# Attention, layer norms and a top-2 mixture of experts

A Trainium2 kernel in raw Bass, and a series of changes to it. Each change is traced through the code, then its result is given.

The kernel normalises 128 batches of 64 tokens, attends to a context under a causal mask, routes each batch to two of eight experts, and normalises the sum. Each engine runs its own program inside one block, and only semaphores order the programs against one another. In the attention phase `steps(i)` covers eight score tiles, with scores, softmax, transpose, value product, projection and second norm of different tiles overlapped on the PSUM banks. In the expert phase the sync queue and Pool gather four batches per half block from `ZT` into `XR`, which lies over `PP[:, 0, :]`. The scalar engine rounds them into `XGH`, Pool subtracts to get `XGL`, and the tensor engine multiplies both parts by the expert's weights.

## The inputs

The reference program's inputs, by name, type and shape:

~~~text
x: float32 [128, 64, 128]
ctx_1024: float32 [128, 64, 128]
L0_xattn_Wq: float32 [128, 128]
L0_xattn_Wk: float32 [128, 128]
L0_xattn_Wv: float32 [128, 128]
L0_xattn_Wo: float32 [128, 128]
L0_ffn_W1: float32 [8, 128, 512]
L0_ffn_b1: float32 [8, 512]
L0_ffn_W2: float32 [8, 512, 128]
L0_ffn_b2: float32 [8, 128]
L0_ffn_Wr: float32 [128, 8]
L0_ffn_br: float32 [8]
L0_ffn_gamma: float32 [128]
L0_ffn_beta: float32 [128]
~~~

## The kernel

This version passes the check below. Parts that the changes do not touch are left out, as marked.

~~~python
from contextlib import ExitStack
import numpy as np
import concourse.bass as bass
from concourse import mybir
F32 = mybir.dt.float32
F32R = mybir.dt.float32r
BF16 = mybir.dt.bfloat16
I32 = mybir.dt.int32
ALU = mybir.AluOpType
ACT = mybir.ActivationFunctionType
AX = mybir.AxisListType
NB, S, D = 128, 64, 128
H, HD = 16, 8
E, F = 8, 512
FC = F // 128
SCALE = HD ** -0.5
EPS = 1e-5
MASKED = -1e30
NT = NB // 2
NP = NT // 2
GB = 8
HALF = GB // 2 * S
MAXBLK = (2 * NB + (GB - 1) * E) // GB
SLOTS = (MAXBLK + 1) * GB
NOBATCH = NB
def ge(eng, sem, n):
    if isinstance(n, int) and n <= 0:
        return
    eng.wait_ge(sem, n)
LOGIT, EXPW, PROB, TIE, CAND, PICK1, REST, PICK2, CWR, SEL, POS, SLOT = range(12)
def settle(eng, sem):
    eng.wait_ge(sem, 1)
def build(nc, x, ctxT, wq, wk, wv, wo, w1, b1, w2, b2, wr, br, gamma, beta, out):
    es = ExitStack()
    with es:
        def sb(name, shape, dt=F32):
            return es.enter_context(nc.sbuf_tensor(name, shape, dt))
        def sem(name):
            return es.enter_context(nc.semaphore(name))
        X = sb("x_res", [128, NT, D])
        ZT = sb("zT", [128, (NB + GB) * S])
        YT = sb("yT", [128, (NB + GB) * S])
# ... lines 43 to 46 left out
        WR = sb("wr", [128, E])
        BR = sb("br", [128, E])
        GAM = sb("gamma_bc", [128, D])
        BET = sb("beta_bc", [128, D])
        WQ = sb("wq", [128, D])
        WK = sb("wk", [128, D])
        WV = sb("wv", [128, 2, D // 2])
        WO = sb("wo", [128, D])
        WOZ = sb("wo_half", [128, 2, D])
# ... lines 56 to 69 left out
        IOT = sb("iota_int", [128, SLOTS], I32)
        bcol = sb("batch_minus_filler", [128, 2])
        CT = sb("ctxT_pair", [128, 2, 256])
        XN = sb("xn", [128, 2, D])
        XK = sb("xnT_and_kT", [128, 512])
        QR = sb("q_by_row_group", [128, 2, 4, 4, S])
        KM = sb("k_by_head", [128, 2, 4, 4, S])
        VM = sb("v_blocks", [128, 2, 4, 8, 2, HD])
        SS = sb("scores_shifted", [128, 2, 512])
        PP = sb("probs", [128, 4, 512])
        PT = sb("probsT", [128, 2, 512])
        AT = sb("attnT", [128, 2, 2, 128])
        MX = sb("row_max", [128, 2, 8])
        SM = sb("row_sum", [128, 2, 8])
        RC = sb("row_sum_recip", [128, 2, 8])
# ... lines 85 to 92 left out
        ZZ = sb("z_pair", [128, 2, D])
        ZS = sb("z_sums", [128, NB])
        RL = sb("router", [128, 12, E])
        RV = sb("router_cols", [128, 17])
        CWT = sb("combine_T", [E, 128 + 24])
        NE1 = sb("expert_counts", [E, 4])
        NEI = sb("expert_counts_int", [E, 2], I32)
        NEB = sb("expert_blocks_bc", [E, 128])
        STI = sb("block_starts_int", [128, E + 1], I32)
        IDX = sb("slot_batch_int", [1, SLOTS], I32)
        OH = PP[:, 2:4, 0:SLOTS]
        OHF = PP[:, 1, 0:SLOTS]
        CW = sb("slot_weight", [128, SLOTS])
        XR = PP[:, 0:1, :].rearrange("p a (h t) -> p (a h) t", h=2)
        XGH = sb("gather_hi", [128, 2, HALF], F32R)
        XGL = sb("gather_lo", [128, 2, HALF], F32R)
# ... lines 109 to 113 left out
        G = QR[:, :, :, :, :].rearrange("p a b c d -> p (a b c d)").rearrange("p (h c t) -> p h c t", h=2, c=FC)
        GH = sb("gelu_hi", [128, 2, FC, HALF], F32R)
        GL = sb("gelu_lo", [128, 2, FC, HALF], F32R)
# ... lines 117 to 120 left out
        CWX = [SS[:, 0, :], SS[:, 1, :], PT[:, 0, :], PT[:, 1, :]]
        YN = KM[:, :, :, :, :].rearrange("p a b c d -> p (a b c d)").rearrange("p (k m d) -> p k m d", k=4, m=4)
        bank = [es.enter_context(nc.psum_tensor(f"bank{n}", [128, 512], F32)) for n in range(8)]
# ... lines 124 to 164 left out
        def expert_bounds(engine, e2):
            return load_values(engine, STI[0:1, bass.ds(2 * e2, 3)], 0, MAXBLK)
        def half_batches(engine, g, half):
            return load_values(engine, IDX[0:1, bass.ds(8 * g + 4 * half, 4)], 0, NB + GB - 1,
                               "a batch or filler by the one-hots")
        def hidden_bank(half, c):
            return bank[c if half == 0 else (4, 5, 0, 1)[c]]
        @block.sync
        def _(sp):
            def load_expert(w1e, w2e, par):
                sp.dma_start(W1R[:, par, :], w1e).then_inc(d_ex[par], 16)
                sp.dma_start(W2R[:, par, :].rearrange("p (c d) -> p c d", d=D),
                             w2e.rearrange("(c p) d -> p c d", p=128)).then_inc(d_ex[par], 16)
            def gather(g):
                for half in range(2):
                    b = half_batches(mybir.EngineType.SP, g, half)
                    sp.wait_ge(g_lo, 2 * g + (half + 1))
                    for k in range(3):
                        sp.dma_start(XR[:, half, S * k:S * k + S],
                                     ZT[:, bass.ds(b[k] * S, S)]).then_inc(d_xr[half], 16)
            def gather_experts(e2, more):
                bounds = expert_bounds(mybir.EngineType.SP, e2)
                for par in range(2):
                    with sp.Fori(bounds[par], bounds[par + 1]) as g:
                        gather(g)
                    if not more and par == 0:
                        sp.wait_ge(v_w, E - 1)
                        load_expert(w1[0], w2[0], 0)
                    elif more:
                        settle(sp, v_setup)
                        sp.wait_ge(v_w, 2 * e2 + (par + 1))
                        load_expert(w1[bass.ds(2 * e2 + (par + 2), 1)].rearrange("o p f -> (o p) f"),
                                    w2[bass.ds(2 * e2 + (par + 2), 1)].rearrange("o f d -> (o f) d"), par)
                return bounds[2]
# ... lines 199 to 210 left out
            sp.dma_start(X[:, 4:8, :], xv[:, 4:8, :]).then_inc(d_x, 16)
            sp.wait_ge(g_const, 3)
            sp.dma_start(B2A[0:E, :], b2).then_inc(d_late, 16)
            with sp.Fori(1, NP // 2 - 1) as i:
                sp.wait_ge(d_x, 16 * i + 16)
                sp.dma_start(X[:, bass.ds(i * 4 + 4, 4), :], xv[:, bass.ds(i * 4 + 4, 4), :]).then_inc(d_x, 16)
                for par in range(2):
                    sp.wait_ge(p_v, 2 * i + (par - 1))
                    sp.dma_start(CT[:, par, :], ctxT[:, bass.ds(i * 512 + par * 256, 256)]).then_inc(d_ct[par], 16)
            for par in range(2):
                sp.wait_ge(p_v, NP - 3 + par)
# ... lines 222 to 230 left out
            for k in range(4):
                sp.nop().then_inc(d_out[k], 16)
            ov = out.rearrange("(t p) d -> p t d", p=128)
            with sp.Fori(0, 4) as o:
                for k in range(4):
                    sp.wait_ge(v_out, o * 4 + (k + 1))
                    sp.dma_start(ov[:, bass.ds(o * 16 + 4 * k, 4), :], YN[:, k, :, :]).then_inc(d_out[k], 16)
            for k in range(4):
                sp.wait_ge(d_out[k], 80)
        @block.tensor
        def _(pe):
            def prep_xk(P, par):
                ge(pe, a_xn, P + 1)
                ge(pe, a_q, P)
                for k in range(2):
                    nc.tensor.transpose(J0[:, 128 * k:128 * k + 128], XN[:, k, :], ident[:, :])
                nc.tensor.matmul(J0[:, 256:512], WK[:, :], CT[:, par, :], start=True, stop=True).then_inc(p_xk, 1)
            def prep_q(P):
                ge(pe, a_xk, P + 1)
                nc.tensor.matmul(J0[:, 0:256], WQ[:, :], XK[:, 0:256], start=True, stop=True).then_inc(p_q, 1)
            def prep_v(P, par, x2_before):
                ge(pe, v_x2, x2_before)
                ge(pe, a_v, P)
                for b in range(4):
                    for j2 in range(2):
                        mm = nc.tensor.matmul(J1[64 * j2:64 * j2 + 64, 64 * b:64 * b + 64],
                                              CT[:, par, 64 * b:64 * b + 64], WV[:, j2, :], start=True, stop=True)
                mm.then_inc(p_v, 1)
            def scores(i, k):
                U, P, s, par, ps = 8 * i + k, 2 * i + k // 4, k % 4, k // 4 % 2, S_ps[k % 2]
                if s == 0:
                    ge(pe, a_q, P + 1)
                    ge(pe, g_km, P + 1)
                ge(pe, v_sub, U - 1)
                nc.tensor.matmul(ps[:, :], identb[:, :], cmask[:, :, :].rearrange("p a k -> p (a k)"),
                                 start=True, stop=False, skip_group_check=True)
                for rp in range(2):
                    mm = nc.tensor.matmul(ps[:, 256 * rp:256 * rp + 256],
                                          QR[:, par, s, 2 * rp:2 * rp + 2, :].rearrange("p a k -> p (a k)"),
                                          KM[:, par, s, :, :].rearrange("p a k -> p (a k)"),
                                          start=False, stop=True, skip_group_check=True)
                mm.then_inc(p_s, 1)
            def turn(i, k):
                U = 8 * i + k
                ge(pe, g_norm, U + 1)
                ge(pe, a_pt, U - 1)
                for b in range(4):
                    mm = nc.tensor.transpose(T_ps[k % 2][:, 128 * b:128 * b + 128],
                                             PP[:, k % 4, 128 * b:128 * b + 128], ident[:, :])
                mm.then_inc(p_t, 1)
            def attend(i, k):
                U, P, T, s, par = 8 * i + k, 2 * i + k // 4, 4 * i + k // 2, k % 4, k // 4 % 2
                if s == 0:
                    ge(pe, a_v, P + 1)
                if s % 2 == 0:
                    ge(pe, a_at, T - 1)
                ge(pe, a_pt, U + 1)
                for b in range(4):
                    mm = nc.tensor.matmul(A_ps[k // 2 % 2][32 * b:32 * b + 32, 128 * (k % 2):128 * (k % 2) + 128],
                                          VM[:, par, s, 2 * b:2 * b + 2, :, :].rearrange("p a b c -> p (a b c)"),
                                          PT[:, k % 2, 128 * b:128 * b + 128], start=True, stop=True)
                mm.then_inc(p_pv, 1)
            def project(T, t, z_before, v_before):
                ge(pe, a_at, T + 1)
                ge(pe, v_x2, T)
                ge(pe, a_zt, z_before)
                ge(pe, a_v, v_before)
                for b in range(2):
                    for r2 in range(2):
                        mm = nc.tensor.matmul(J1[64 * b:64 * b + 64, 0:D], AT[:, t, b, 64 * r2:64 * r2 + 64],
                                              WOZ[:, r2, :], start=(r2 == 0), stop=(r2 == 1))
                mm.then_inc(p_w, 1)
            def turn_z(P, x2_before):
                ge(pe, a_z, P + 1)
                ge(pe, v_x2, x2_before)
                if isinstance(P, int):
                    ge(pe, a_zt, P)
                for k in range(2):
                    mm = nc.tensor.transpose(J1[:, 128 * k:128 * k + 128], ZZ[:, k, :], ident[:, :])
                mm.then_inc(p_zt, 1)
            def steps(i):
                static = isinstance(i, int)
                for u in range(8):
                    P, U, s, h = 2 * i + u // 4, 8 * i + u, u % 4, u // 4
                    more = not static or P + 1 < NP
                    if not static or U < NB:
                        scores(i, u)
                    if not static or 0 <= U - 3 < NB:
                        turn(i, u - 3)
                    if s == 0 and more:
                        pe.wait_ge(d_ct[(h + 1) % 2], 16 * i + 16 * (h + 1))
                        prep_xk(P + 1, (h + 1) % 2)
                    if not static or 0 <= U - 4 < NB:
                        attend(i, u - 4)
                    if s == 1 and more:
                        prep_q(P + 1)
                    if s == 0 and (not static or 0 <= P - 2 < NP):
                        project(4 * i + (2 * h - 3), 1, P - 3, P + 1 if not static else min(P + 1, NP))
                    if s == 1 and (not static or 0 <= P - 3 < NP):
                        turn_z(P - 3, 4 * i + 2 * h - 2 if not static else min(2 * P - 2, NT))
                    if s == 2 and (not static or 0 <= P - 1 < NP):
                        project(4 * i + (2 * h - 2), 0, P - 2, P + 1 if not static else min(P + 1, NP))
                    if s == 3 and more:
                        prep_v(P + 1, (h + 1) % 2, 4 * i + 2 * h - 1)
            pe.wait_ge(g_const, 1)
            pe.wait_ge(d_w, 64)
            pe.wait_ge(d_ct[0], 16)
            prep_xk(0, 0)
            prep_q(0)
            prep_v(0, 0, 0)
            pe.wait_ge(g_const, 3)
            pe.wait_ge(v_setup, 4)
            steps(0)
            steps(1)
            with pe.Fori(2, NB // 8 - 1) as i:
                steps(i)
            steps(NB // 8 - 1)
            steps(NB // 8)
            turn_z(NP - 1, NT)
            pe.wait_ge(d_late, 96)
            pe.wait_ge(v_zs, NP)
            pe.wait_ge(a_q, NP)
            nc.tensor.matmul(J0[:, 0:E], ZS[:, :], WR[:, :], start=True, stop=True).then_inc(p_r, 1)
            pe.wait_ge(v_r, 2)
# ... lines 355 to 361 left out
            nc.tensor.matmul(J0[0:1, 0:SLOTS], bcol[:, 0:1], OH[:, 0, :], start=True, stop=False)
            nc.tensor.matmul(J0[0:1, 0:SLOTS], bcol[:, 1:2], OHF, start=False, stop=True).then_inc(p_r, 1)
            pe.wait_ge(v_r, 5)
            nc.tensor.matmul(J1[:, 0:SLOTS], ones[:, :], OH[:, 1, :], start=True, stop=True).then_inc(p_r, 1)
            pe.nop().then_inc(p_h, 8)
            pe.nop().then_inc(p_o, 2)
            pe.wait_ge(v_r, 7)
            pe.wait_ge(g_w0, 2)
            with pe.Fori(0, E // 2) as e2:
                bounds = expert_bounds(mybir.EngineType.PE, e2)
                for par in range(2):
                    pe.wait_ge(v_w, 2 * e2 + (par + 1))
                    pe.nop().then_inc(p_begun, 1)
                    with pe.Fori(bounds[par], bounds[par + 1]) as g:
                        for half in range(2):
                            pe.wait_ge(g_lo, 2 * g + (half + 3))
                            for c in range(FC):
                                last = 8 * g + 4 * half + c + (3 if (half, c) in ((0, 0), (0, 1), (1, 2), (1, 3)) else 1)
# ... lines 380 to 385 left out
                        for half in range(2):
                            pe.wait_ge(v_c, 8 * g + (4 * half + 4))
                            ps = bank[6 + half][:, 0:HALF]
                            for c in range(FC):
                                pe.wait_ge(g_gl if c < 2 else v_gl, 4 * g + (2 * half + c % 2 + 5))
                                cols = slice(128 * c, 128 * c + 128)
                                nc.tensor.matmul(ps, W2H[:, par, cols], GH[:, half, c, :], start=(c == 0), stop=False)
# ... lines 393 to 408 left out
        def _(act):
            def prep_v(P, par):
                act.wait_ge(p_v, P + 1)
                ge(act, p_pv, 4 * P - 4)
                for j2 in range(2):
                    rows = slice(64 * j2, 64 * j2 + 64)
                    ins = nc.scalar.activation(VM[rows, par, :, :, j2, :].rearrange("p b g d -> p (b g) d"),
                                               J1[rows, 0:256].rearrange("p (n d) -> p n d", d=HD), ACT.Copy)
                    ins.then_inc(a_vh if j2 == 0 else a_v, 1)
            def prep_xk(P):
                act.wait_ge(p_xk, P + 1)
                ge(act, g_km, P)
                ge(act, p_q, P)
                nc.scalar.activation(XK[:, :], J0[:, :], ACT.Copy).then_inc(a_xk, 1)
            def prep_q(P, par):
                act.wait_ge(p_q, P + 1)
                ge(act, p_s, 4 * P - 4)
                for r in range(4):
                    rows = slice(32 * r, 32 * r + 32)
                    nc.scalar.activation(QR[rows, par, :, r, :], J0[rows, 0:256].rearrange("p (b q) -> p b q", q=S),
                                         ACT.Copy).then_inc(a_q if r == 3 else a_qp, 1)
            def norm1(P):
                act.wait_ge(v_sh1, P + 1)
                ge(act, p_xk, P)
                for k in range(2):
                    nc.scalar.activation(XN[:, k, :], X[:, bass.ds(2 * P + k, 1), :].rearrange("p o d -> p (o d)"),
                                         ACT.Identity, bias=SH1[:, k:k + 1],
                                         scale=RS1[:, k:k + 1]).then_inc(a_xnp if k == 0 else a_xn, 1)
            def norm2(P):
                act.wait_ge(v_sh2, P + 1)
                ge(act, p_zt, P)
                for k in range(2):
                    nc.scalar.activation(ZZ[:, k, :], X[:, bass.ds(2 * P + k, 1), :].rearrange("p o d -> p (o d)"),
                                         ACT.Identity, bias=SH2[:, k:k + 1],
                                         scale=RS2[:, k:k + 1]).then_inc(a_zp if k == 0 else a_z, 1)
            def keep_z(P):
                act.wait_ge(p_zt, P + 1)
                nc.scalar.activation(ZT[:, bass.ds(P * 256, 256)], J1[:, 0:256], ACT.Copy).then_inc(a_zt, 1)
            def steps(i):
                static = isinstance(i, int)
                for u in range(8):
                    P, U, s, h = 2 * i + u // 4, 8 * i + u, u % 4, u // 4
                    more = not static or P + 1 < NP
                    if s == 0 and (not static or 1 <= P < NP):
                        prep_v(P, h)
                    if not static or 0 <= U - 1 < NB:
                        act.wait_ge(v_sub, U)
                        ge(act, p_t, U - 4)
                        nc.scalar.activation(PP[:, (u - 1) % 4, :], SS[:, (u - 1) % 2, :], ACT.Exp,
                                             scale=SCALE).then_inc(a_exp, 1)
                    if s == 1 and more:
                        prep_xk(P + 1)
                    if s == 2 and more:
                        prep_q(P + 1, (h + 1) % 2)
                    if not static or 0 <= U - 3 < NB:
                        act.wait_ge(p_t, U - 2)
                        ge(act, p_pv, U - 4)
                        nc.scalar.activation(PT[:, (u - 3) % 2, :], T_ps[(u - 3) % 2][:, :],
                                             ACT.Copy).then_inc(a_pt, 1)
                    if s == 3 and (not static or P + 2 < NP):
                        norm1(P + 2)
                    if s == 0 and (not static or 0 <= P - 3 < NP):
                        norm2(P - 3)
                    if u % 2 == 1 and (not static or 0 <= U - 5 < NB):
                        t = (u - 5) // 2 % 2
                        act.wait_ge(p_pv, U - 3)
                        ge(act, p_w, 4 * i + (u // 2 - 3))
                        nc.scalar.activation(AT[:, t, :, :].rearrange("p b q -> p (b q)"),
                                             A_ps[t][:, 0:256], ACT.Copy).then_inc(a_at, 1)
                    if s == 1 and (not static or 0 <= P - 3 < NP):
                        keep_z(P - 3)
            act.wait_ge(g_const, 1)
            nc.scalar.activation(RV[:, 16:17], eps[:, 0:1], ACT.Exp)
            norm1(0)
            prep_xk(0)
            act.wait_ge(v_setup, 2)
            prep_q(0, 0)
            act.wait_ge(v_setup, 3)
            prep_v(0, 0)
            norm1(1)
# ... lines 489 to 500 left out
            act.wait_ge(v_r, 1)
            nc.scalar.activation(RL[:, EXPW, :], RL[:, LOGIT, :], ACT.Exp, bias=RV[:, 1:2]).then_inc(a_r, 1)
            act.wait_ge(v_rt, 1)
            nc.scalar.activation(RV[:, 9:10], RV[:, 8:9], ACT.Exp).then_inc(a_r, 1)
            split_hi(1, 0)
            act.wait_ge(g_const, 6)
            act.wait_ge(a_zt, NP)
            nc.scalar.activation(YT[:, :], ZT[:, :], ACT.Copy).then_inc(a_yt, 1)
            nc.scalar.activation(RV[:, 15:16], RV[:, 8:9], ACT.Gelu)
            act.nop().then_inc(a_g, 8)
            act.wait_ge(v_r, 6)
            def gather_hi(g, half):
                act.wait_ge(d_xr[half], 48 * g + 48)
                act.wait_ge(g_xr, 2 * g + (half + 1))
                act.wait_ge(p_h, 8 * g + (4 * half + 4))
                nc.scalar.activation(XGH[:, half, :], XR[:, half, :], ACT.Copy).then_inc(a_hi, 1)
            for half in range(2):
                gather_hi(0, half)
            with act.Fori(0, E // 2) as e2:
                bounds = expert_bounds(mybir.EngineType.Activation, e2)
                for par in range(2):
                    settle(act, v_setup)
                    act.wait_ge(p_o, 2 * bounds[par] + 2)
                    split_hi(e2 + (par + 1), 1 - par)
                    act.wait_ge(v_b1, 2 * e2 + (par + 1))
                    with act.Fori(bounds[par], bounds[par + 1]) as g:
                        for half in range(2):
                            for c in range(FC):
                                ps, b1e = hidden_bank(half, c)[:, 0:HALF], B1E[:, par, c:c + 1]
                                act.wait_ge(p_h, 8 * g + (4 * half + c + 9))
                                if c == 0:
                                    act.wait_ge(p_o, 2 * g + (half + 1))
                                act.wait_ge(g_gl if c < 2 else v_gl, 4 * g + (2 * half + c % 2 + 1))
                                if c == 0:
                                    nc.scalar.activation(GH[:, half, c, :], ps, ACT.Gelu, bias=b1e).then_inc(a_gh, 1)
# ... lines 536 to 543 left out
            act.wait_ge(v_c, 8 * blocks + 8)
            act.wait_ge(g_lo, 2 * blocks + 4)
            for k in range(3):
                token_weights(k, k)
            with act.Fori(0, 4) as o:
                for k in range(4):
# ... lines 550 to 552 left out
                    for m in range(4):
                        nc.scalar.activation(YN[:, k, m, :], bank[k][:, 128 * m:128 * m + 128], ACT.Identity,
                                             bias=NB3[:, k, m:m + 1],
                                             scale=RS3[:, k, m:m + 1]).then_inc(a_yn if m == 3 else a_ynp, 1)
        @block.vector
        def _(dve):
            chain = [0]
            def link(ins):
                chain[0] += 1
                ins.then_inc(v_chain, 1)
                dve.wait_ge(v_chain, chain[0])
# ... lines 564 to 602 left out
            def steps(i):
                static = isinstance(i, int)
                for u in range(8):
                    P, U, s, h = 2 * i + u // 4, 8 * i + u, u % 4, u // 4
                    if s == 1:
                        T, slot, k2, late = 4 * i + (2 * h - 3), (2 * h + 1) % 4, 1, not static or 0 <= P - 2 < NP
                    else:
                        T, slot, k2, late = 4 * i + (2 * h - 2), (2 * h - 2) % 4, 0, not static or 0 <= P - 1 < NP
                    late = late and s % 2 == 1
                    before, now, k = not static or 0 <= U - 1 < NB, not static or U < NB, (u - 1) % 8
                    if late:
                        residual(T)
                    if now:
                        ps = S_ps[u % 2][:, :].rearrange("p (n k) -> p n k", k=S)
                        dve.wait_ge(p_s, U + 1)
                        nc.vector.reduce_max(MX[:, u % 2, :], ps, AX.X).then_inc(v_max, 1)
                    if before:
                        dve.wait_ge(a_exp, U)
                        nc.vector.reduce_sum(SM[:, k % 2, :], PP[:, k % 4, :].rearrange("p (n k) -> p n k", k=S),
                                             AX.X).then_inc(v_sum, 1)
                    if late:
                        stats2(T, k2)
                    if now:
                        dve.wait_ge(v_max, U + 1)
                        ge(dve, a_exp, U - 1)
                        nc.vector.tensor_tensor(SS[:, u % 2, :].rearrange("p (n k) -> p n k", k=S), ps,
                                                MX[:, u % 2, :].unsqueeze(2).to_broadcast([128, 8, S]),
                                                ALU.subtract).then_inc(v_sub, 1)
                    if before:
                        dve.wait_ge(v_sum, U)
                        ge(dve, g_norm, U - 2)
                        nc.vector.reciprocal(RC[:, k % 2, :], SM[:, k % 2, :]).then_inc(v_rcp, 1)
                    if late:
                        mean2(T, slot, k2)
                    if s == 0 and (not static or P + 2 < NP):
                        dve.wait_ge(d_x, 16 * i + 32)
                        stats1(P + 2)
                    if s == 2 and (not static or P + 2 < NP):
                        shift1(P + 2)
                    if s == 3 and (not static or 0 <= P - 3 < NP):
                        zsum(P - 3)
                    if s == 3 and (not static or 0 <= P - 2 < NP):
                        shift2(P - 2, h)
            dve.nop().then_inc(v_setup, 1)
            dve.wait_ge(d_x, 16)
            stats1(0)
            nc.vector.memset(QR[:, :, :, :, :], 0.0).then_inc(v_setup, 1)
            shift1(0)
            dve.wait_ge(g_const, 2)
            link(nc.vector.tensor_reduce(jmask[:, :], grp8[:, :].rearrange("p (r j) -> p j r", j=4), AX.X, ALU.add))
            link(nc.vector.tensor_reduce(r2mask[:, :], grp16[:, :].rearrange("p (a b) -> p b a", b=2), AX.X, ALU.add))
            nc.vector.memset(VM[:, :, :, :, :, :], 0.0).then_inc(v_setup, 1)
            dve.wait_ge(d_w, 64)
            link(nc.vector.tensor_scalar(WOZ[:, 0, :], WO[:, :], r2mask[:, 0:1], None, ALU.mult))
            nc.vector.tensor_scalar(WOZ[:, 1, :], WO[:, :], r2mask[:, 1:2], None, ALU.mult).then_inc(v_setup, 1)
            stats1(1)
            shift1(1)
# ... lines 660 to 662 left out
                steps(i)
            steps(NB // 8 - 1)
            steps(NB // 8)
            zsum(NP - 1)
            def pick(w, onehot, top, least):
                link(nc.vector.reduce_max(RV[:, top:top + 1], RL[:, w, :], AX.X))
                link(nc.vector.tensor_scalar(RL[:, TIE, :], RL[:, w, :], RV[:, top:top + 1], None, ALU.is_equal))
                link(nc.vector.scalar_tensor_tensor(RL[:, CAND, :], RL[:, TIE, :], -float(E), iota_e[:, :],
                                                    ALU.mult, ALU.add))
                link(nc.vector.tensor_reduce(RV[:, least:least + 1], RL[:, CAND, :], AX.X, ALU.min))
                link(nc.vector.tensor_scalar(RL[:, onehot, :], RL[:, CAND, :], RV[:, least:least + 1], None,
                                             ALU.is_equal))
            dve.wait_ge(g_const, 4)
            dve.wait_ge(p_r, 1)
            link(nc.vector.scalar_tensor_tensor(RL[:, LOGIT, :], J0[:, 0:E], 1.0 / S, BR[:, :], ALU.mult, ALU.add))
            link(nc.vector.reduce_max(RV[:, 0:1], RL[:, LOGIT, :], AX.X))
            nc.vector.tensor_scalar(RV[:, 1:2], RV[:, 0:1], -1.0, None, ALU.mult).then_inc(v_r, 1)
            dve.wait_ge(a_r, 1)
            link(nc.vector.reduce_sum(RV[:, 2:3], RL[:, EXPW, :], AX.X))
            link(nc.vector.reciprocal(RV[:, 3:4], RV[:, 2:3]))
            link(nc.vector.tensor_scalar(RL[:, PROB, :], RL[:, EXPW, :], RV[:, 3:4], None, ALU.mult))
            pick(PROB, PICK1, 4, 5)
            link(nc.vector.scalar_tensor_tensor(RL[:, REST, :], RL[:, PICK1, :], -4.0, RL[:, PROB, :],
                                                ALU.mult, ALU.add))
            pick(REST, PICK2, 6, 7)
# ... lines 688 to 691 left out
            link(nc.vector.tensor_tensor(RV[:, 12:13], RV[:, 9:10], RV[:, 11:12], ALU.mult))
            link(nc.vector.tensor_scalar(RL[:, TIE, :], RL[:, PICK1, :], RV[:, 11:12], None, ALU.mult))
            link(nc.vector.scalar_tensor_tensor(RL[:, CWR, :], RL[:, PICK2, :], RV[:, 12:13], RL[:, TIE, :],
                                                ALU.mult, ALU.add))
            nc.vector.tensor_tensor(RL[:, SEL, :], RL[:, PICK1, :], RL[:, PICK2, :], ALU.add).then_inc(v_r, 1)
            dve.wait_ge(p_r, 2)
            link(nc.vector.tensor_scalar(NEI[:, 0:1], A_ps[1][0:E, 0:1], float(GB - 1), None, ALU.add))
            link(nc.vector.tensor_scalar(NEI[:, 1:2], NEI[:, 0:1], 3, None, ALU.arith_shift_right))
            link(nc.vector.tensor_scalar(NE1[:, 0:1], NEI[:, 1:2], 1.0, None, ALU.max))
            link(nc.vector.tensor_copy(RL[:, POS, :], A_ps[0][:, 0:E]))
            link(nc.vector.tensor_copy(CWT[:, 0:128], J1[0:E, 0:128]))
            nc.vector.tensor_scalar(NEB[:, :], ones[0:E, :], NE1[:, 0:1], None, ALU.mult).then_inc(v_r, 1)
            dve.wait_ge(g_const, 5)
            dve.wait_ge(p_r, 3)
            link(nc.vector.tensor_copy(STI[:, :], J0[:, 0:E + 1]))
            link(nc.vector.scalar_tensor_tensor(RL[:, SLOT, :], J0[:, 0:E], float(GB), RL[:, POS, :],
                                                ALU.mult, ALU.add))
            for n, onehot in enumerate((PICK1, PICK2)):
                link(nc.vector.tensor_tensor(RL[:, TIE, :], RL[:, SLOT, :], RL[:, onehot, :], ALU.mult))
                link(nc.vector.reduce_sum(RV[:, 13 + n:14 + n], RL[:, TIE, :], AX.X))
                link(nc.vector.tensor_scalar(OH[:, n, :], iota_s[:, :], RV[:, 13 + n:14 + n], None, ALU.is_equal))
            link(nc.vector.tensor_scalar(CW[:, :], OH[:, 0, :], RV[:, 11:12], None, ALU.mult))
            link(nc.vector.tensor_tensor(OH[:, 0, :], OH[:, 0, :], OH[:, 1, :], ALU.add))
            nc.vector.tensor_tensor(OHF, OH[:, 0, :], iota_f[:, :], ALU.mult).then_inc(v_r, 1)
            nc.vector.scalar_tensor_tensor(OH[:, 1, :], OH[:, 1, :], RV[:, 12:13], CW[:, :],
                                           ALU.mult, ALU.add).then_inc(v_r, 1)
# ... lines 718 to 721 left out
            dve.wait_ge(p_r, 5)
            nc.vector.tensor_copy(CW[:, :], J1[:, 0:SLOTS]).then_inc(v_r, 1)
            dve.nop().then_inc(v_gl, 4)
            dve.nop().then_inc(v_c, 8)
            dve.nop().then_inc(v_w, 1)
            nc.vector.tensor_copy(B1E[:, 0, :], B1A[:, 0, :]).then_inc(v_b1, 1)
            dve.wait_ge(a_yt, 1)
            dve.wait_ge(v_r, 7)
# ... lines 730 to 761 left out
            def stats3(o, c):
                k = c % 4
                dve.wait_ge(p_y, 4 * o + (c + 1))
                for m in range(4):
                    nc.vector.bn_stats(ST3[:, k, m, :],
                                       bank[k][:, 128 * m:128 * m + 128]).then_inc(v_bn3 if m == 3 else v_bn3p, 1)
                settle(dve, v_setup)
                dve.wait_ge(v_bn3, 4 * o + (c + 1))
                for m in range(4):
                    nc.vector.bn_aggr(MV3[:, k, m, :], ST3[:, k, m, :]).then_inc(v_mv3 if m == 3 else v_mv3p, 1)
            def shift3(o, c):
                k = c % 4
# ... lines 774 to 776 left out
            def finish(o, c):
                k = c % 4
                dve.wait_ge(g_gam, 4 * o + (c + 1))
                nc.vector.tensor_tensor(YN[:, k, 3, :], YN[:, k, 3, :], GAM[:, :], ALU.mult).then_inc(v_gam, 1)
                nc.vector.tensor_tensor(YN[:, k, 0:3, :], YN[:, k, 0:3, :], X[:, bass.ds(16 * o + 4 * c, 3), :],
                                        ALU.add).then_inc(v_outp, 1)
# ... lines 783 to 801 left out
        def _(pool):
            chain = [0]
            def link(ins):
                chain[0] += 1
                ins.then_inc(g_chain, 1)
                pool.wait_ge(g_chain, chain[0])
# ... lines 808 to 822 left out
            keep(grp16[:, :], ALU.is_ge, 15, [[16, 8]], -1)
            pool.nop().then_inc(g_const, 1)
            def causal_mask():
                fill((cmask[:, :, :], 0.0), (B2A[:, :], 0.0))
                link(nc.gpsimd.tensor_copy(identb[:, :], ident[:, :]))
                for q0 in (0, 64):
                    keep(cmask[q0:q0 + 64, :, :], ALU.is_ge, 0, [[0, 8], [-1, S]], 1, MASKED)
                pool.nop().then_inc(g_const, 1)
            def rstd(mv, rs, eps_sem, rs_sem, n):
                nc.gpsimd.tensor_tensor(rs, mv, eps[:, 0:rs.shape[-1]], ALU.add).then_inc(eps_sem, 1)
                pool.wait_ge(eps_sem, n)
                nc.gpsimd.tensor_tensor(rs, rs, minus_half[:, 0:rs.shape[-1]], ALU.pow).then_inc(rs_sem, 1)
            def rstd1(P):
                pool.wait_ge(v_mv1, 2 * P + 2)
                ge(pool, a_xn, P)
                rstd(MV1[:, :, 1], RS1[:, :], g_eps1, g_rs1, P + 1)
# ... lines 839 to 842 left out
            def spread_k(P, par, batches):
                pool.wait_ge(a_xk, P + 1)
                ge(pool, p_s, 4 * P - 4)
                for b in batches:
                    ins = nc.gpsimd.tensor_tensor(KM[:, par, b, :, :],
                                                  XK[:, 256 + S * b:256 + S * b + S].unsqueeze(1)
                                                  .to_broadcast([128, 4, S]),
                                                  jmask[:, :].unsqueeze(2).to_broadcast([128, 4, S]), ALU.mult)
                    ins.then_inc(g_km if b == 3 else g_kmb, 1)
            def x_plus_beta(P, tile):
                pool.wait_ge(a_z, P + 1)
                xp = X[:, bass.ds(tile, 2), :]
                nc.gpsimd.tensor_tensor(xp, xp, BET[:, :].unsqueeze(1).to_broadcast([128, 2, D]),
                                        ALU.add).then_inc(g_xb, 1)
            def steps(i):
                static = isinstance(i, int)
                for u in range(8):
                    P, U, s, h = 2 * i + u // 4, 8 * i + u, u % 4, u // 4
                    more = not static or P + 1 < NP
                    if s in (1, 2) and more:
                        spread_k(P + 1, (h + 1) % 2, (2 * s - 2, 2 * s - 1))
                    if not static or 0 <= U - 1 < NB:
                        k = (u - 1) % 8
                        pp = PP[:, k % 4, :].rearrange("p (n k) -> p n k", k=S)
                        pool.wait_ge(v_rcp, U)
                        nc.gpsimd.tensor_tensor(pp, pp, RC[:, k % 2, :].unsqueeze(2).to_broadcast([128, 8, S]),
                                                ALU.mult).then_inc(g_norm, 1)
                    if s == 0 and (not static or 0 <= P - 4 < NP):
                        x_plus_beta(P - 4, 4 * i + (2 * h - 8))
                    if s == 1 and (not static or P + 2 < NP):
                        rstd1(P + 2)
                    if s == 2 and (not static or 0 <= P - 2 < NP):
                        rstd2(P - 2, h)
# ... lines 876 to 884 left out
            link(nc.gpsimd.iota(IOT[:, 0:1], pattern=[[0, 1]], base=-NOBATCH, channel_multiplier=1))
            link(nc.gpsimd.tensor_copy(bcol[:, 0:1], IOT[:, 0:1]))
            link(nc.gpsimd.iota(IOT[:, :], pattern=[[1, SLOTS]], base=0, channel_multiplier=0))
            link(nc.gpsimd.tensor_copy(iota_e[:, :], IOT[:, 0:E]))
            pool.nop().then_inc(g_const, 1)
            steps(1)
            with pool.Fori(2, NB // 8 - 1) as i:
                steps(i)
            steps(NB // 8 - 1)
            steps(NB // 8)
            x_plus_beta(NP - 2, NT - 4)
            x_plus_beta(NP - 1, NT - 2)
            link(nc.gpsimd.tensor_copy(iota_s[:, :], IOT[:, :]))
            link(nc.gpsimd.iota(IOT[:, :], pattern=[[0, SLOTS // GB], [1, GB]], base=0, channel_multiplier=0))
            link(nc.gpsimd.tensor_copy(iota_f[:, :], IOT[:, :]))
            pool.nop().then_inc(g_const, 1)
            pool.wait_ge(a_pt, NB)
            pool.wait_ge(p_pv, NB)
            for t in (ZT[:, NB * S:], B1A[:, E, :], CWT[:, 128:], SS[:, :, :], PT[:, :, :]):
                link(nc.gpsimd.memset(t, 0.0))
            pool.nop().then_inc(g_const, 1)
            pool.wait_ge(a_whi, 2)
            nc.gpsimd.tensor_tensor(W1L[:, 0, :], W1R[:, 0, :], W1H[:, 0, :], ALU.subtract).then_inc(g_w0, 1)
            nc.gpsimd.tensor_tensor(W2L[:, 0, :], W2R[:, 0, :], W2H[:, 0, :], ALU.subtract).then_inc(g_w0, 1)
            pool.nop().then_inc(g_lo, 2)
            pool.nop().then_inc(g_gl, 4)
            def gather_lo(g, half):
                pool.wait_ge(a_hi, 2 * g + (half + 1))
                nc.gpsimd.tensor_tensor(XGL[:, half, :], XR[:, half, :], XGH[:, half, :],
                                        ALU.subtract).then_inc(g_lo, 1)
            def gather_last(g, half):
                b = pool.value_load(IDX[0:1, bass.ds(8 * g + (4 * half + 3), 1)], min_val=0, max_val=NB + GB - 1)
                nc.gpsimd.tensor_copy(XR[:, half, 3 * S:4 * S], ZT[:, bass.ds(b * S, S)]).then_inc(g_xr, 1)
            pool.wait_ge(v_r, 6)
            pool.wait_ge(a_zt, NP)
            for half in range(2):
                gather_last(0, half)
            for half in range(2):
                gather_lo(0, half)
            blocks = pool.value_load(STI[0:1, E:E + 1], min_val=1, max_val=MAXBLK)
            with pool.Fori(0, blocks) as g:
                for half in range(2):
                    pool.wait_ge(p_o, 2 * g + (half + 1))
                    for c in range(2):
                        if c == 0:
                            pool.wait_ge(a_g, 8 * g + (4 * half + 9))
                        else:
                            pool.wait_ge(v_gh, 6 * g + (3 * half + 1))
                        nc.gpsimd.tensor_tensor(GL[:, half, c, :], G[:, half, c, :], GH[:, half, c, :],
                                                ALU.subtract).then_inc(g_gl, 1)
                    gather_last(g + 1, half)
                for half in range(2):
                    gather_lo(g + 1, half)
            def rstd3(o, c):
                pool.wait_ge(v_mv3, 4 * o + (c + 1))
                rstd(MV3[:, c % 4, :, 1], RS3[:, c % 4, :], g_eps3, g_rs3, 4 * o + (c + 1))
            def scale3(o, c):
                yn = YN[:, c % 4, 0:3, :]
                pool.wait_ge(a_yn, 4 * o + (c + 1))
                nc.gpsimd.tensor_tensor(yn, yn, GAM[:, :].unsqueeze(1).to_broadcast([128, 3, D]),
                                        ALU.mult).then_inc(g_gam, 1)
            for c in range(4):
                rstd3(0, c)
                if c >= 1:
                    scale3(0, c - 1)
            with pool.Fori(1, 4) as o:
                for c in range(4):
                    rstd3(o, c)
                    scale3(o, c - 1)
            scale3(3, 3)
def kernel(**inputs):
    import concourse.bacc as bacc
# ... lines 957 to 980 left out
    args = {k: nc.dram_tensor("in_" + k, v.shape, F32, kind="ExternalInput").ap() for k, v in arrays.items()}
    out = nc.dram_tensor("out", (NB * S, D), F32, kind="ExternalOutput").ap()
# ... lines 983 to 986 left out
~~~

## The check

Each version is built for the chip and then run in the instruction-level simulator with its race detector on. The run must end, and the outputs must be finite and agree with the reference within bounds. A version can fail by a data race (a PSUM bank conflict among them), a semaphore race, a deadlock, NaN or inf, wrong values, a read of memory that it has not written, or a refusal by the build. The simulator fills memory that was never written with NaN and refuses most reads of bytes that still belong to an earlier tile.

## Change 1, to the kernel above

~~~diff
--- before.py
+++ after.py
@@ -22,6 +22,7 @@
 HALF = GB // 2 * S
 MAXBLK = (2 * NB + (GB - 1) * E) // GB
 SLOTS = (MAXBLK + 1) * GB
+DMA_BATCHES = (3, 2)
 NOBATCH = NB
 def ge(eng, sem, n):
     if isinstance(n, int) and n <= 0:
@@ -179,7 +180,7 @@
                 for half in range(2):
                     b = half_batches(mybir.EngineType.SP, g, half)
                     sp.wait_ge(g_lo, 2 * g + (half + 1))
-                    for k in range(3):
+                    for k in range(DMA_BATCHES[half]):
                         sp.dma_start(XR[:, half, S * k:S * k + S],
                                      ZT[:, bass.ds(b[k] * S, S)]).then_inc(d_xr[half], 16)
             def gather_experts(e2, more):
@@ -317,17 +318,17 @@
                         scores(i, u)
                     if not static or 0 <= U - 3 < NB:
                         turn(i, u - 3)
+                    if not static or 0 <= U - 4 < NB:
+                        attend(i, u - 4)
                     if s == 0 and more:
                         pe.wait_ge(d_ct[(h + 1) % 2], 16 * i + 16 * (h + 1))
                         prep_xk(P + 1, (h + 1) % 2)
-                    if not static or 0 <= U - 4 < NB:
-                        attend(i, u - 4)
-                    if s == 1 and more:
-                        prep_q(P + 1)
                     if s == 0 and (not static or 0 <= P - 2 < NP):
                         project(4 * i + (2 * h - 3), 1, P - 3, P + 1 if not static else min(P + 1, NP))
                     if s == 1 and (not static or 0 <= P - 3 < NP):
                         turn_z(P - 3, 4 * i + 2 * h - 2 if not static else min(2 * P - 2, NT))
+                    if s == 1 and more:
+                        prep_q(P + 1)
                     if s == 2 and (not static or 0 <= P - 1 < NP):
                         project(4 * i + (2 * h - 2), 0, P - 2, P + 1 if not static else min(P + 1, NP))
                     if s == 3 and more:
@@ -510,8 +511,8 @@
             act.nop().then_inc(a_g, 8)
             act.wait_ge(v_r, 6)
             def gather_hi(g, half):
-                act.wait_ge(d_xr[half], 48 * g + 48)
-                act.wait_ge(g_xr, 2 * g + (half + 1))
+                act.wait_ge(d_xr[half], 16 * DMA_BATCHES[half] * g + 16 * DMA_BATCHES[half])
+                act.wait_ge(g_xr, 3 * g + (2 * half + 1))
                 act.wait_ge(p_h, 8 * g + (4 * half + 4))
                 nc.scalar.activation(XGH[:, half, :], XR[:, half, :], ACT.Copy).then_inc(a_hi, 1)
             for half in range(2):
@@ -912,13 +913,14 @@
                 pool.wait_ge(a_hi, 2 * g + (half + 1))
                 nc.gpsimd.tensor_tensor(XGL[:, half, :], XR[:, half, :], XGH[:, half, :],
                                         ALU.subtract).then_inc(g_lo, 1)
-            def gather_last(g, half):
-                b = pool.value_load(IDX[0:1, bass.ds(8 * g + (4 * half + 3), 1)], min_val=0, max_val=NB + GB - 1)
-                nc.gpsimd.tensor_copy(XR[:, half, 3 * S:4 * S], ZT[:, bass.ds(b * S, S)]).then_inc(g_xr, 1)
+            def gather_copy(g, half, k):
+                b = pool.value_load(IDX[0:1, bass.ds(8 * g + (4 * half + k), 1)], min_val=0, max_val=NB + GB - 1)
+                nc.gpsimd.tensor_copy(XR[:, half, S * k:S * k + S], ZT[:, bass.ds(b * S, S)]).then_inc(g_xr, 1)
             pool.wait_ge(v_r, 6)
             pool.wait_ge(a_zt, NP)
-            for half in range(2):
-                gather_last(0, half)
+            gather_copy(0, 0, 3)
+            gather_copy(0, 1, 2)
+            gather_copy(0, 1, 3)
             for half in range(2):
                 gather_lo(0, half)
             blocks = pool.value_load(STI[0:1, E:E + 1], min_val=1, max_val=MAXBLK)
@@ -932,7 +934,12 @@
                             pool.wait_ge(v_gh, 6 * g + (3 * half + 1))
                         nc.gpsimd.tensor_tensor(GL[:, half, c, :], G[:, half, c, :], GH[:, half, c, :],
                                                 ALU.subtract).then_inc(g_gl, 1)
-                    gather_last(g + 1, half)
+                    if half == 0:
+                        gather_copy(g + 1, 0, 3)
+                        pool.wait_ge(g_lo, 2 * g + 4)
+                        gather_copy(g + 1, 1, 2)
+                    else:
+                        gather_copy(g + 1, 1, 3)
                 for half in range(2):
                     gather_lo(g + 1, half)
             def rstd3(o, c):
~~~

The third batch of each second half moves from a sync-queue DMA to a `gather_copy` on Pool, with counts adjusted and a `g_lo` wait added, and `steps` on the tensor engine reorders `attend`, `prep_xk`, `prep_q` and `turn_z`. Two things are to be checked: whether each `XR` column is rewritten only after its last read, and whether the new tensor-engine order leaves every wait satisfiable.

Pool's nop puts 2 on `g_lo`, and `gather_lo(g, half)`, itself behind `a_hi` from `gather_hi(g, half)`, raises it to 2g + half + 3. `pool.wait_ge(g_lo, 2 * g + 4)` therefore ends both reads of `XR[:, 1, :]` before Pool rewrites columns 128:192 and, later, 192:256. `gather_copy(g + 1, 0, 3)` follows `a_g` at 8g + 9, a gelu behind `p_h` at 8g + 9, whose matmuls wait for `g_lo` at 2g + 3. The sync queue's columns keep their own `g_lo` wait. `d_xr[1]` gains 32 per block against 32g + 32; `g_xr` gains three against 3g + 1 and 3g + 3.

At step U, `attend` needs `a_pt` at U - 3, a copy in scalar step U - 1. What precedes that copy there needs matmuls from tensor step U - 2 or earlier, never this step's `prep_xk`; the copy's `p_t` comes from step U - 1. `turn_z` needs `norm2(P - 3)` and the residual of the `project` at s == 0. `prep_q` needs `a_xk`, produced ahead of `keep_z`. Neither waits for the other, so every wait is met.

Verdict: it passes the check.

Result: the version passed the check.

## Change 2, to the kernel above

~~~diff
--- before.py
+++ after.py
@@ -672,7 +672,7 @@
                 link(nc.vector.tensor_reduce(RV[:, least:least + 1], RL[:, CAND, :], AX.X, ALU.min))
                 link(nc.vector.tensor_scalar(RL[:, onehot, :], RL[:, CAND, :], RV[:, least:least + 1], None,
                                              ALU.is_equal))
-            dve.wait_ge(g_const, 4)
+            dve.wait_ge(g_const, 2)
             dve.wait_ge(p_r, 1)
             link(nc.vector.scalar_tensor_tensor(RL[:, LOGIT, :], J0[:, 0:E], 1.0 / S, BR[:, :], ALU.mult, ALU.add))
             link(nc.vector.reduce_max(RV[:, 0:1], RL[:, LOGIT, :], AX.X))
@@ -701,7 +701,6 @@
             link(nc.vector.tensor_copy(RL[:, POS, :], A_ps[0][:, 0:E]))
             link(nc.vector.tensor_copy(CWT[:, 0:128], J1[0:E, 0:128]))
             nc.vector.tensor_scalar(NEB[:, :], ones[0:E, :], NE1[:, 0:1], None, ALU.mult).then_inc(v_r, 1)
-            dve.wait_ge(g_const, 5)
             dve.wait_ge(p_r, 3)
             link(nc.vector.tensor_copy(STI[:, :], J0[:, 0:E + 1]))
             link(nc.vector.scalar_tensor_tensor(RL[:, SLOT, :], J0[:, 0:E], float(GB), RL[:, POS, :],
~~~

The vector engine's wait for `g_const` at 4 before the routing is lowered to 2, and its later wait for `g_const` at 5 is removed. Two things are to be checked: whether Pool's write of `iota_e` is ordered before `pick` reads it, and whether Pool's writes of `iota_s` and `iota_f` are ordered before the vector engine builds `OH` and `OHF`.

`iota_e` is filled by a linked `tensor_copy` ahead of Pool's `steps(1)`, and `link` makes Pool wait on `g_chain` until that copy has completed. In its own steps the vector engine runs `ge(dve, g_norm, U - 2)`, for the last time at U = 128, hence at 126. Pool adds one to `g_norm` per score tile, and the 126th increment belongs to `steps(15)`, well behind the copy. That wait precedes `pick`, so `iota_e` stays ordered although `g_const` is now awaited only at 2.

`iota_s` and `iota_f` are filled after `steps(NB // 8)` and both closing `x_plus_beta` calls, and the nop behind them is the fifth increment of `g_const`. The deleted `dve.wait_ge(g_const, 5)` is the wait that names it. Ahead of the build of `OH` stand `p_r` at 3, which counts matmuls, and `v_chain`, which counts the vector engine's own instructions. The `g_norm` count of 126 lies before both copies in Pool's program.

The vector engine's read of `iota_s` is thus unordered against Pool's write, a data race. `iota_f` lost the same guard, but `OHF` is built after both halves of `OH`.

Verdict: it fails with a data race.

Result: the version failed with a data race.

~~~text
RaceCondition: Single-core race (core 0)
READ(iota_slot) without proper synchronization with prior op WRITE(iota_slot) which is Pool instruction #445, but this READ is only synchronized with Pool instructions through #442.
Prior Instruction I-4833 :  PL TensorCopy out=[dt.float32@iota_slot_set:[[320, 128], [1, 320]]] in=[dt.int32@iota_int_set:[[320, 128], [1, 320]]]  update:S[g_chain]++1
Current Instruction I-3771 : DVE TensorScalarPtr wait:S[v_chain]>=33 out=[dt.float32@probs_set+1024:[[2048, 128], [1, 320]]] in=[dt.float32@iota_slot_set:[[320, 128], [1, 320]], dt.float32@router_cols_set+13:[[17, 128], [1, 1]]] op0=AluOpType.is_equal reverse0=False op1=AluOpType.bypass reverse1=False apply_transpose=False is_tensor_scalar_addr=False is_scalar_tensor_tensor=False is_tensor_tensor_scan=False negate_second_output=False  update:S[v_chain]++1
~~~

## Change 3, to the kernel above

~~~diff
--- before.py
+++ after.py
@@ -22,6 +22,7 @@
 HALF = GB // 2 * S
 MAXBLK = (2 * NB + (GB - 1) * E) // GB
 SLOTS = (MAXBLK + 1) * GB
+DMA_BATCHES = (3, 2)
 NOBATCH = NB
 def ge(eng, sem, n):
     if isinstance(n, int) and n <= 0:
@@ -179,7 +180,7 @@
                 for half in range(2):
                     b = half_batches(mybir.EngineType.SP, g, half)
                     sp.wait_ge(g_lo, 2 * g + (half + 1))
-                    for k in range(3):
+                    for k in range(DMA_BATCHES[half]):
                         sp.dma_start(XR[:, half, S * k:S * k + S],
                                      ZT[:, bass.ds(b[k] * S, S)]).then_inc(d_xr[half], 16)
             def gather_experts(e2, more):
@@ -317,17 +318,17 @@
                         scores(i, u)
                     if not static or 0 <= U - 3 < NB:
                         turn(i, u - 3)
+                    if not static or 0 <= U - 4 < NB:
+                        attend(i, u - 4)
                     if s == 0 and more:
                         pe.wait_ge(d_ct[(h + 1) % 2], 16 * i + 16 * (h + 1))
                         prep_xk(P + 1, (h + 1) % 2)
-                    if not static or 0 <= U - 4 < NB:
-                        attend(i, u - 4)
-                    if s == 1 and more:
-                        prep_q(P + 1)
                     if s == 0 and (not static or 0 <= P - 2 < NP):
                         project(4 * i + (2 * h - 3), 1, P - 3, P + 1 if not static else min(P + 1, NP))
                     if s == 1 and (not static or 0 <= P - 3 < NP):
                         turn_z(P - 3, 4 * i + 2 * h - 2 if not static else min(2 * P - 2, NT))
+                    if s == 1 and more:
+                        prep_q(P + 1)
                     if s == 2 and (not static or 0 <= P - 1 < NP):
                         project(4 * i + (2 * h - 2), 0, P - 2, P + 1 if not static else min(P + 1, NP))
                     if s == 3 and more:
@@ -510,8 +511,8 @@
             act.nop().then_inc(a_g, 8)
             act.wait_ge(v_r, 6)
             def gather_hi(g, half):
-                act.wait_ge(d_xr[half], 48 * g + 48)
-                act.wait_ge(g_xr, 2 * g + (half + 1))
+                act.wait_ge(d_xr[half], 16 * DMA_BATCHES[half] * g + 16 * DMA_BATCHES[half])
+                act.wait_ge(g_xr, 3 * g + (2 * half + 1))
                 act.wait_ge(p_h, 8 * g + (4 * half + 4))
                 nc.scalar.activation(XGH[:, half, :], XR[:, half, :], ACT.Copy).then_inc(a_hi, 1)
             for half in range(2):
@@ -894,13 +895,7 @@
             steps(NB // 8)
             x_plus_beta(NP - 2, NT - 4)
             x_plus_beta(NP - 1, NT - 2)
-            link(nc.gpsimd.tensor_copy(iota_s[:, :], IOT[:, :]))
-            link(nc.gpsimd.iota(IOT[:, :], pattern=[[0, SLOTS // GB], [1, GB]], base=0, channel_multiplier=0))
-            link(nc.gpsimd.tensor_copy(iota_f[:, :], IOT[:, :]))
-            pool.nop().then_inc(g_const, 1)
-            pool.wait_ge(a_pt, NB)
-            pool.wait_ge(p_pv, NB)
-            for t in (ZT[:, NB * S:], B1A[:, E, :], CWT[:, 128:], SS[:, :, :], PT[:, :, :]):
+            for t in (ZT[:, NB * S:], B1A[:, E, :], CWT[:, 128:]):
                 link(nc.gpsimd.memset(t, 0.0))
             pool.nop().then_inc(g_const, 1)
             pool.wait_ge(a_whi, 2)
@@ -939,9 +934,9 @@
                 pool.wait_ge(v_mv3, 4 * o + (c + 1))
                 rstd(MV3[:, c % 4, :, 1], RS3[:, c % 4, :], g_eps3, g_rs3, 4 * o + (c + 1))
             def scale3(o, c):
-                yn = YN[:, c % 4, 0:3, :]
+                yn = YN[:, c % 4, :, :]
                 pool.wait_ge(a_yn, 4 * o + (c + 1))
-                nc.gpsimd.tensor_tensor(yn, yn, GAM[:, :].unsqueeze(1).to_broadcast([128, 3, D]),
+                nc.gpsimd.tensor_tensor(yn, yn, GAM[:, :].unsqueeze(1).to_broadcast([128, 4, D]),
                                         ALU.mult).then_inc(g_gam, 1)
             for c in range(4):
                 rstd3(0, c)
~~~

The change shortens the second half's DMA gather, alters `gather_hi`'s counts, reorders tensor-engine steps, drops Pool's `iota_s`/`iota_f` writes, one `g_const` increment and the `SS`/`PT` memsets, and widens `scale3`. Two things are to be checked: whether Pool's gathers supply the `XR` columns and `g_xr` counts `gather_hi` needs, and whether remaining readers and waiters of `iota_s`, `iota_f` and `g_const` are still served.

`gather` now fills columns 0:128 of the second half and `gather_last` fills 192:256, so columns 128:192 receive no batch. `g_xr` stands at 2 ahead of Pool's loop, while `gather_hi(0, 1)` asks for 3. The third increment lies inside the loop, behind `gather_lo(0, 1)`, which waits for `a_hi` at 2 from that same `gather_hi`. This circle is not what is met first.

`g_const` had six increments and loses one, so the nop behind the three memsets is the fifth, and `act.wait_ge(g_const, 6)` parks the scalar engine before any `gather_hi`. The vector engine is not held by this. Both `a_r` increments stand ahead of that line, and `dve.wait_ge(g_const, 5)` is met by the memsets' nop.

It therefore reaches `link(nc.vector.tensor_scalar(OH[:, n, :], iota_s[:, :], ...` with n = 0. The diff deleted the `tensor_copy` that filled `iota_s`, so this instruction reads unwritten memory while the scalar engine is merely parked. `iota_f` is read afterwards, for `OHF`. The widened `scale3`, which with `finish` applies `GAM` twice to row 3, comes later still.

Verdict: it reads memory that it has not written, or goes out of bounds.

Result: the version read memory that it had not written, or went out of bounds.

~~~text
RuntimeError: Attempt to read data for sbuf tensor iota_slot (id: 34) accessed memory that's uninitialized
~~~
